# A change to a kernel

A Trainium2 kernel in Tile. Each change is traced through the code before it is run; then its result is given, and at the end why.

## The inputs

From the reference program:

~~~python
kernel_name = 'mk_gps_d2_gnn_r8_799b79'
~~~

The reference program's inputs, by name, type and shape:

~~~text
x: float32 [1250, 1024]
src: int32 [21250]
dst: int32 [21250]
L0_gnn_W: float32 [1024, 1024]
L0_gnn_b: float32 [1024]
L0_mix_Wq: float32 [1024, 1024]
L0_mix_bq: float32 [1024]
L0_mix_Wk: float32 [1024, 1024]
L0_mix_bk: float32 [1024]
L0_mix_Wv: float32 [1024, 1024]
L0_mix_bv: float32 [1024]
L0_mix_Wo: float32 [1024, 1024]
L0_mix_bo: float32 [1024]
L0_mix_projection: float32 [16, 256, 64]
L0_ffn_router_gate: float32 [1024, 8]
L0_ffn_gate_w: float32 [8, 1024, 512]
L0_ffn_up_w: float32 [8, 1024, 512]
L0_ffn_down_w: float32 [8, 512, 1024]
L1_gnn_W_self0: float32 [1024, 1024]
L1_gnn_W_neigh0: float32 [1024, 1024]
L1_gnn_b0: float32 [1024]
L1_gnn_W_self1: float32 [1024, 1024]
L1_gnn_W_neigh1: float32 [1024, 1024]
L1_gnn_b1: float32 [1024]
L1_mix_Wq: float32 [1024, 1024]
L1_mix_bq: float32 [1024]
L1_mix_Wk: float32 [1024, 1024]
L1_mix_bk: float32 [1024]
L1_mix_Wv: float32 [1024, 1024]
L1_mix_bv: float32 [1024]
L1_mix_Wo: float32 [1024, 1024]
L1_mix_bo: float32 [1024]
L1_mix_P: float32 [16, 64, 64]
L1_ffn_w12: float32 [8, 512, 1024]
L1_ffn_w3: float32 [8, 1024, 256]
L1_ffn_gate_w: float32 [8, 1024]
~~~

## The kernel

This version passes the check below. Parts that the changes do not touch are left out, as marked.

~~~python
from contextlib import ExitStack
from itertools import islice
from types import SimpleNamespace
import concourse.bass as bass
import concourse.tile as tile
from concourse import mybir
from concourse.masks import make_identity
from concourse._compat import with_exitstack
F32 = mybir.dt.float32
F32R = mybir.dt.float32r
F16 = mybir.dt.float16
BF16 = mybir.dt.bfloat16
I32 = mybir.dt.int32
U32 = mybir.dt.uint32
AF = mybir.ActivationFunctionType
OP = mybir.AluOpType
AX = mybir.AxisListType
PSUM = bass.MemoryType.PSUM
DRAM = bass.MemoryType.DRAM
P = 128
N = 1250
D = 1024
KB = D // P
T = 10
TS = [min(P, N - P * t) for t in range(T)]
TOK = [slice(P * t, P * t + TS[t]) for t in range(T)]
CHUNKS = [(0, 418), (418, 416), (834, 416)]
GROUPS = [(0, 4), (4, 8), (8, 10)]
NE = 21250
EC = NE // P
EB = 8
ADJ_D = P * 12210
HEADS = 16
F0 = 256
E = 8
I0 = 512
H1 = 256
CAP = 391
SLOTS = 392
WIDTHS = [224, 248, 272, 296, 320, 344, 368, 392]
B = 32
NI = 13
NG = 4
ROWS = NI * B
WAVES = [(0, 4), (4, 8), (8, 10)]
BLOCKS = 10
UC = 4
NU = 12
COLS = NU * UC
COUNTS = [P * (c + 1) for c in range(UC)]
WIDTHS1 = [64, 128, 192, 256, 320, 384, 448, 512]
LN_EPS = 1e-5
EXACT = 4096.0
@with_exitstack
def tile_gps(ctx: ExitStack, tc: tile.TileContext, a: dict, out: bass.AP):
    nc = tc.nc
    const = ctx.enter_context(tc.tile_pool(name="const", bufs=1))
    e = SimpleNamespace(
        wpool=ctx.enter_context(tc.tile_pool(name="weights", bufs=3)),
        small=ctx.enter_context(tc.tile_pool(name="small", bufs=3)),
        psum=ctx.enter_context(tc.tile_pool(name="psum", bufs=8, space=PSUM)))
    dram = ctx.enter_context(tc.tile_pool(name="dram", bufs=1, space=DRAM))
    ctx.enter_context(nc.allow_low_precision(reason="0/1 matrices are exact in bf16, edge counts in float32r"))
    e.ident = const.tile([P, P], F32, name="ident")
    make_identity(nc, e.ident)
    e.eps_t = const.tile([P, 1], F32, name="eps_t")
    nc.vector.memset(e.eps_t, LN_EPS)
    e.iota8 = const.tile([P, T, E], F32, name="iota8")
    nc.gpsimd.iota(e.iota8, pattern=[[0, T], [1, E]], base=0, channel_multiplier=0,
                   allow_small_or_imprecise_dtypes=True)
    e.ones_r = const.tile([P, P], F32R, name="ones_r")
    nc.vector.tensor_scalar(e.ones_r, e.ident, 0.0, 1.0, op0=OP.mult, op1=OP.add)
    e.ones = e.ones_r.bitcast(F32)
    e.dinv = const.tile([P, T], F32, name="dinv")
    e.minv = const.tile([P, T], F32, name="minv")
    e.many = const.tile([1, 1], I32, name="many")
    e.x1n_d = dram.tile([N + 1, D], F32, name="x1n_d")
    e.y_d = dram.tile([E * ROWS + 1, D], F32, name="y_d")
    e.slot_of = const.tile([P, T, 2], I32, name="slot_of")
    e.wts = const.tile([P, T, 2], F32, name="wts")
    e.adj_d = [dram.tile([ADJ_D, 1], F32, name=f"adj{i}_d") for i in range(2)]
    e.key_d = dram.tile([EC + 1, P], F32, name="key_d")
    e.x3n_d = dram.tile([N, D], F32, name="x3n_d")
    e.res_d = [dram.tile([N, D], F32, name=f"res{i}_d") for i in range(4)]
# ... lines 85 to 88 left out
def network(tc: tile.TileContext, a: dict, out: bass.AP, env: SimpleNamespace, exact: bool):
# ... lines 90 to 94 left out
    AGG = F32 if exact else F32R
    turn = [0]
    def evac(dst, src):
        turn[0] += 1
        if turn[0] % 2:
            nc.scalar.copy(dst, src)
        else:
            nc.vector.tensor_copy(dst, src)
    def bank(name):
        return psum.tile([P, 512], F32, name=name, tag="bank")
    def load_w(src, c0, name, rows=D, queue=None):
        w = wpool.tile([P, rows // P, 512], F32, name=name, tag="w")
        (queue or nc.sync).dma_start(w, src[:, c0:c0 + 512].rearrange("(k p) f -> p k f", p=P))
        return w
    def bcast(pool, src, c0, n, name, **kw):
        b = pool.tile([P, n], F32, name=name, **kw)
        nc.sync.dma_start(b, bass.AP(tensor=src.tensor, offset=src.offset + c0, ap=[[0, P], [1, n]]))
        return b
    def layernorm(dst, x, ts, last_on_act=False):
        st = small.tile([P, 2, 6], F32, name="st")
        for j in range(2):
            nc.vector.bn_stats(st[:ts, j, :], x[:, j * 512:(j + 1) * 512])
        mv = small.tile([P, 2], F32, name="mv")
        nc.vector.bn_aggr(mv[:ts], st[:ts].rearrange("p a b -> p (a b)"))
        sd = small.tile([P, 1], F32, name="sd")
        nc.scalar.activation(sd[:ts], mv[:ts, 1:2], AF.Sqrt, bias=eps_t[:ts])
        rs = small.tile([P, 1], F32, name="rs")
        nc.vector.reciprocal(rs[:ts], sd[:ts])
        if last_on_act:
            mm = small.tile([P, 1], F32, name="mm")
# ... lines 125 to 128 left out
    def transpose_rows(dst, src, t, nblk):
        ts = TS[t]
        for b0 in range(0, nblk, 4):
            pt = bank("pt")
            for b in range(4):
                nc.tensor.transpose(pt[:, b * P:b * P + ts], src[:, (b0 + b) * P:(b0 + b + 1) * P], ident[:ts, :ts])
            evac(dst[:, b0:b0 + 4, TOK[t]], pt.rearrange("p (b q) -> p b q", b=4)[:, :, :ts])
    def rows_of(xT, t, w, name, nk=KB, cols=512):
        pr = bank(name)
        for k in range(nk):
            nc.tensor.matmul(pr[:TS[t], :cols], xT[:, k, TOK[t]], w[:, k, :], start=(k == 0), stop=(k == nk - 1))
        return pr
    def parts_of(pool, shape, name):
        return [pool.tile(shape, AGG, name=name + half) for half in (("",) if exact else ("_hi", "_lo"))]
    def split(parts, src, scale=None):
        if scale is None:
            nc.scalar.copy(parts[0], src)
        else:
            nc.scalar.activation(parts[0], src, AF.Copy, scale=scale)
        if not exact:
            if scale is None:
                nc.vector.tensor_sub(parts[1], src, parts[0].bitcast(F32))
            else:
                nc.vector.scalar_tensor_tensor(parts[1], src, scale, parts[0].bitcast(F32), op0=OP.mult,
                                               op1=OP.subtract)
    def residual(pool, i, t, cols, bias):
        xr = pool.tile([P, 512], F32, name="xr", bufs=3)
        nc.sync.dma_start(xr[:TS[t]], (a["x"] if i is None else env.res_d[i])[TOK[t], cols])
        nc.gpsimd.tensor_add(xr[:TS[t]], xr[:TS[t]], bias[:TS[t]])
        return xr
    def by_width(n, widths, work):
        if len(widths) == 1:
            return work(widths[0])
        m = len(widths) // 2
        with tc.If(n <= widths[m - 1]) as cmp:
            by_width(n, widths[:m], work)
        with cmp.Else():
            by_width(n, widths[m:], work)
    s_x0 = ExitStack()
    xT = s_x0.enter_context(tc.tile_pool(name="x0T", bufs=1)).tile([P, KB, N], F32, name="x0T")
    w0 = load_w(a["L0_mix_Wk"], 0, "wk", queue=nc.scalar), load_w(a["L0_mix_Wv"], 0, "wv", queue=nc.scalar)
    def first_rows(lnp, t):
        ts = TS[t]
        xt = lnp.tile([P, D], F32, name="xt")
        nc.sync.dma_start(xt[:ts], a["x"][TOK[t], :])
        xn = lnp.tile([P, D], F32, name="xn")
        layernorm(xn[:ts], xt[:ts], ts)
        transpose_rows(xT, xn[:ts], t, KB)
    def edge_keys(edp, ew, enp):
        ezero = enp.tile([P, 407], F32, name="ezero")
# ... lines 179 to 183 left out
        for j, name in enumerate(("src", "dst")):
            ei = enp.tile([P, EC + 1], I32, name=name + "_i")
# ... lines 186 to 191 left out
            ef = enp.tile([P, EC + 1], F32, name=name + "_f")
            nc.vector.tensor_copy(ef, ei)
            ends.append(ef)
        key = edp.tile([P, EC + 1], F32, name="key")
        nc.vector.scalar_tensor_tensor(key, ends[0], float(N), ends[1], op0=OP.mult, op1=OP.add)
        for c0 in range(0, EC + 1, P):
# ... lines 198 to 200 left out
            kt = ew.tile([P, P], F32, name="keyT")
# ... lines 202 to 204 left out
    def edge_blocks(edp, ew, key):
        spare = edp.tile([P, 1], F32, name="spare")
        nc.gpsimd.iota(spare, pattern=[[0, 1]], base=N * N, channel_multiplier=1, allow_small_or_imprecise_dtypes=True)
        weight = edp.tile([P, P], F32, name="weight")
# ... lines 209 to 211 left out
        cnt = edp.tile([P, EC + 1], F32, name="cnt")
        dup = edp.tile([P, EC + 1], F32, name="dup")
        cell = edp.tile([P, EC + 1], I32, name="cell")
        for b0 in range(0, EC + 1, EB):
            n = min(EB, EC + 1 - b0)
            bs = slice(b0, b0 + n)
            row = ew.tile([P, EB, P], F32, name="keyrow")
            nc.sync.dma_start(row[:, :n, :].rearrange("p c q -> p (c q)"),
                              bass.AP(tensor=key_d.tensor, offset=key_d.offset + b0 * P, ap=[[0, P], [1, n * P]]))
            for c in range(n):
                e = b0 + c
                eq = ew.tile([P, P], BF16, name="eq")
# ... lines 224 to 226 left out
            off = ew.tile([P, EB], F32, name="off")[:, :n]
# ... lines 228 to 236 left out
    def normalized_heads(pool, w, b, dstT, before=lambda t: None):
        ready = None
        for t in range(T):
# ... lines 240 to 244 left out
            q = pool.tile([P, 512], F32, name="q")
            ready = q
            nc.vector.tensor_add(q[:ts], pr[:ts], b[:ts])
            sq = pool.tile([P, 512], F32, name="sq")
            nc.scalar.activation(sq[:ts], q[:ts], AF.Square)
            nr = small.tile([P, 8], F32, name="nr")
# ... lines 251 to 253 left out
            rn = small.tile([P, 8], F32, name="rn")
            nc.vector.reciprocal(rn[:ts], nr[:ts])
            nc.vector.tensor_mul(q[:ts].rearrange("p (h d) -> p h d", h=8), q[:ts].rearrange("p (h d) -> p h d", h=8),
                                 rn[:ts].unsqueeze(2).to_broadcast([ts, 8, 64]))
        return lambda: transpose_rows(dstT, ready[:TS[T - 1]], T - 1, 4)
    s_at0 = ExitStack()
    with tc.tile_pool(name="edges", bufs=1, side="right") as edp, \
            tc.tile_pool(name="mix0", bufs=1, side="right") as mp, \
            tc.tile_pool(name="mix0w", bufs=2, side="right") as mw:
        projT = mp.tile([P, HEADS // 2, F0], F32, name="projT")
        nc.scalar.dma_start(projT, a["L0_mix_projection"])
        kv = mp.tile([P, HEADS, 2, 65], F32, name="kv")
        with tc.tile_pool(name="mix0k", bufs=1, side="right") as kp, ExitStack() as s_edges:
            blocks = iter(())
            for half in range(2):
# ... lines 269 to 272 left out
                knT = kp.tile([P, 4, N], F32, name="knT")
                v = kp.tile([P, T, 8, 65], F32, name="v")
                nc.gpsimd.memset(v[:, :, :, 64:65], 1.0)
                if half == 0:
                    with tc.tile_pool(name="ln0", bufs=2) as lnp:
                        last = normalized_heads(mw, wk, bk, knT, before=lambda t: first_rows(lnp, t))
                else:
                    last = normalized_heads(mw, wk, bk, knT, before=lambda t: next(blocks, None))
                for t in range(T):
                    next(blocks, None)
# ... lines 283 to 288 left out
                def key_features(pair, j):
# ... lines 290 to 296 left out
                    for hh in range(2):
                        kf = kfs[2 * pair + hh, j] = kp.tile([P, 2, F0], F32, name=f"kf{hh}", bufs=6 + 2 * hh)
# ... lines 299 to 303 left out
                nj = T // 2
                coming = iter([(pair, j) for pair in range(4) for j in range(nj)])
                for h in range(8):
                    next(blocks, None)
                    for j in range(nj):
                        for step in islice(coming, nj if h + j == 0 else (h * nj + j + 1) % 2):
                            key_features(*step)
                        if j == 0:
# ... lines 312 to 320 left out
                if half == 0 and not exact:
                    ew = s_edges.enter_context(tc.tile_pool(name="edgew", bufs=2))
                    with tc.tile_pool(name="ends", bufs=1) as enp:
                        blocks = edge_blocks(edp, ew, edge_keys(edp, ew, enp))
        attnT = s_at0.enter_context(tc.tile_pool(name="attn0T", bufs=1)).tile([P, KB, N], F32, name="attn0T")
        with tc.tile_pool(name="mix0q", bufs=1, side="right") as qp:
            for half in range(2):
                wq = load_w(a["L0_mix_Wq"], half * 512, "wq")
                bq = bcast(mw, a["L0_mix_bq"], half * 512, 512, "bqk")
                qnT = qp.tile([P, 4, N], F32, name="qnT")
# ... lines 331 to 333 left out
                def features(u):
# ... lines 335 to 337 left out
                    qf = feats[u] = qp.tile([P, 2, 2, 512], F32, name="qf", bufs=2)
# ... lines 339 to 346 left out
                def attend(u):
# ... lines 348 to 351 left out
                    if g == 0:
                        ats[pair] = qp.tile([P, T, P], F32, name="at", bufs=2)
                    at = ats[pair]
                    for hh in range(2):
# ... lines 356 to 361 left out
                        for i0, i1 in ([(0, 4)] if n == 512 else [(0, 1), (1, 2)]):
                            ts = TS[t0 + i0]
                            den = small.tile([P, 4], F32, name="den")
# ... lines 365 to 368 left out
                def turned(pair):
                    at = ats.pop(pair)
                    for t0, t1 in GROUPS:
                        pt = bank("pat")
                        for i, t in enumerate(range(t0, t1)):
                            nc.tensor.transpose(pt[:, i * P:i * P + TS[t]], at[:TS[t], t, :], ident[:TS[t], :TS[t]])
                        n = sum(TS[t0:t1])
                        nc.scalar.copy(attnT[:, half * 4 + pair, t0 * P:t0 * P + n], pt[:, :n])
                last = normalized_heads(mw, wq, bq, qnT, before=lambda t: features(0) if t == T - 1 else None)
                for u in range(len(units)):
                    if u == 1:
# ... lines 380 to 387 left out
    adj = s_adj.enter_context(tc.tile_pool(name="adj", bufs=1, side="right")).tile([P, T, N], AGG, name="adj")
    with tc.tile_pool(name="wo0", bufs=1) as bp:
        tables = [d[0:N * N, :].rearrange("(s d) o -> s (d o)", d=N) for d in adj_d]
        most = bp.tile([P, T], F32, name="most")
        nc.vector.memset(most, 0.0)
        for s in range(T):
            for c0 in (0, N // 2):
                cols = slice(c0, c0 + N // 2)
                two = []
                for i in range(2):
                    two.append(bp.tile([P, N // 2], F32, name=f"table{i}", bufs=2))
# ... lines 399 to 410 left out
        if not exact:
            most1 = bp.tile([P, 1], F32, name="most1")
# ... lines 413 to 418 left out
    if not exact:
        with tc.tile_pool(name="deg", bufs=1) as dp:
            degs = dp.tile([2, N], F32, name="degs")
# ... lines 422 to 439 left out
    def loops(op):
        for s in range(T):
            own = adj[:TS[s], s, TOK[s]]
            nc.gpsimd.tensor_tensor(own, own.bitcast(F32), ident[:TS[s], :TS[s]], op=op)
    def aggregate(pa, by_node, parts, to, t0=None):
        for s in range(T):
            for i, part in enumerate(parts):
                edges = adj[:TS[s], s, to]
                feats = part[:TS[s], s, :] if by_node else part[:TS[s], s, t0]
                nc.tensor.matmul(pa, edges if by_node else feats, feats if by_node else edges,
                                 start=(s == 0 and i == 0), stop=(s == T - 1 and i == len(parts) - 1))
    def top2(pool, vals, nt):
        mx = pool.tile([P, nt, E], F32, name="mx")
        ix = pool.tile([P, nt, E], U32, name="ix")
# ... lines 454 to 456 left out
        ixf = pool.tile([P, nt, 2], F32, name="ixf")
        nc.vector.tensor_copy(ixf, ix[:, :, 0:2])
        oh = pool.tile([P, 2, nt, E], F32, name="oh")
# ... lines 460 to 463 left out
    def weigh(pool, oh, w, nt, name):
        g = pool.tile([P, nt, E], F32, name=name)
        g2 = pool.tile([P, nt, E], F32, name=name + "2")
        nc.vector.tensor_mul(g, oh[:, 0], w[:, :, 0:1].to_broadcast([P, nt, E]))
        nc.vector.tensor_mul(g2, oh[:, 1], w[:, :, 1:2].to_broadcast([P, nt, E]))
        nc.vector.tensor_add(g, g, g2)
        return g
    loops(OP.add)
    s_gcn, s_route, s_table = ExitStack(), ExitStack(), ExitStack()
    gp = s_gcn.enter_context(tc.tile_pool(name="gcn", bufs=1, side="right"))
    gw = s_gcn.enter_context(tc.tile_pool(name="gcnw", bufs=2, side="right"))
    def gcn_features(half):
        w = load_w(a["L0_gnn_W"], half * 512, "wgcn")
        b = bcast(gp, a["L0_gnn_b"], half * 512, 512, "bgcn")
        hn = parts_of(gp, [P, T, 512], "hn")
        for t in range(T):
            pr = rows_of(xT, t, w, "ph")
            split([h[:TS[t], t, :] for h in hn], pr[:TS[t]], dinv[:TS[t], t:t + 1])
        return hn, b
    def gcn_rows(t, hn, b, x, spread=False):
        pg = bank("pg")
        aggregate(pg[:TS[t]], True, hn, TOK[t])
        r = gw.tile([P, 512], F32, name="rgcn")
        nc.vector.scalar_tensor_tensor(r[:TS[t]], pg[:TS[t]], dinv[:TS[t], t:t + 1], b[:TS[t]],
                                       op0=OP.mult, op1=OP.add)
        if spread:
            nc.scalar.activation(r[:TS[t]], r[:TS[t]], AF.Relu)
            nc.gpsimd.tensor_add(x, r[:TS[t]], x)
        else:
            nc.vector.scalar_tensor_tensor(x, r[:TS[t]], 0.0, x, op0=OP.max, op1=OP.add)
    hn, b = gcn_features(0)
    for t in range(T):
        xr = gw.tile([P, 512], F32, name="xrg", bufs=3)
# ... lines 497 to 501 left out
    rp = s_route.enter_context(tc.tile_pool(name="route0", bufs=1))
    idx = rp.tile([P, E * NG], I32, name="idx")
    idx_q = rp.tile([P, 4, E * NG], I32, name="idx_q")
    taken = rp.tile([1, E], I32, name="taken")
    with tc.tile_pool(name="route0a", bufs=1) as ra, tc.tile_pool(name="route0w", bufs=2) as rw:
        zero = ra.tile([P, KB], F32, name="zero")
# ... lines 508 to 510 left out
        token = ra.tile([P, T, 2], F32, name="token")
        nc.gpsimd.iota(token, pattern=[[P, T], [0, 2]], base=1, channel_multiplier=1,
                       allow_small_or_imprecise_dtypes=True)
        slots = ra.tile([P, P], F32, name="slots")
        nc.gpsimd.iota(slots, pattern=[[1, P]], base=0, channel_multiplier=0, allow_small_or_imprecise_dtypes=True)
        quarter = ra.tile([P, 1], F32, name="quarter")
        for j in range(4):
            nc.vector.memset(quarter[j * B:(j + 1) * B], float(j))
        before = ra.tile([P, P], BF16, name="before")
# ... lines 520 to 522 left out
        rg = ra.tile([P, KB, E], F32, name="rg")
        nc.sync.dma_start(rg, a["L0_ffn_router_gate"].rearrange("(k p) e -> p k e", p=P))
        lg = ra.tile([P, T, E], F32, name="lg")
        nc.vector.memset(lg, 0.0)
        wts = env.wts
        expert = ra.tile([P, T, 2], F32, name="expert")
        g2 = ra.tile([P, T, 40], F32, name="g2")
        nc.vector.memset(g2, 0.0)
        oh2 = ra.tile([P, 2, T, 40], F32, name="oh2")
        nc.vector.memset(oh2, 0.0)
        gT = ra.tile([40, N], F32R, name="gT")
        ohT = ra.tile([40, 2, N], F32R, name="ohT")
        count = ra.tile([P, T, 2, 6], F32, name="count")
        nc.vector.memset(count, 0.0)
        counted = {}
        power = ra.tile([P, 1], F32, name="power")
        def normalise(t, xt):
            ts = TS[t]
            xn = rw.tile([P, D], F32, name="xn1")
            layernorm(xn[:ts], xt[:ts], ts, last_on_act=t < T - 1)
            if t == T - 1:
                tc.keep_in_program_order(nc.scalar.activation(power, eps_t, AF.Exp))
            nc.sync.dma_start(x1n_d[TOK[t], :], xn[:ts])
            return xn
        def logits(t, xn):
            ts = TS[t]
            xnt = rw.tile([P, KB, P], F32, name="xnt")
# ... lines 550 to 559 left out
        def choose(t0, t1):
            nt, tt = t1 - t0, slice(t0, t1)
            l = lg[:, tt, :]
            m = rw.tile([P, nt], F32, name="m")
# ... lines 564 to 571 left out
            den = rw.tile([P, nt], F32, name="dentop")
# ... lines 573 to 577 left out
            gr = rw.tile([P, nt, E], F32R, name="gr")
# ... lines 579 to 584 left out
        def turn_over(t0, t1):
            n = sum(TS[t0:t1])
            for src, dst in ((g2, gT), (oh2[:, 0], ohT[:, 0]), (oh2[:, 1], ohT[:, 1])):
                pt = bank("ptg")
                for i, t in enumerate(range(t0, t1)):
                    nc.tensor.transpose(pt[:40, i * P:i * P + TS[t]], src[:TS[t], t, :], ident[:TS[t], :TS[t]])
                nc.scalar.copy(dst[:, t0 * P:t0 * P + n], pt[:40, :n])
        def add_count(t, k, row, mask=None, op=None):
            n = row.shape[1]
            c = counted[t, k] = counted.get((t, k), -1) + 1
            junk = rw.tile([P, 512], BF16, name="junk")
            if mask is None:
                nc.vector.tensor_scalar(junk[:TS[t], :n], row, wts[:TS[t], t, k:k + 1], None, op0=op, op1=OP.add,
                                        accum_out=count[:TS[t], t, k, c:c + 1])
            else:
                nc.vector.scalar_tensor_tensor(junk[:TS[t], :n], row, wts[:TS[t], t, k:k + 1], mask, op0=OP.is_equal,
                                               op1=OP.mult, accum_out=count[:TS[t], t, k, c:c + 1])
# ... lines 602 to 615 left out
        def rank(wave):
            t0, t1 = WAVES[wave]
            for k in range(2):
                for t in range(t0):
                    compare(t, k, t0, t1)
                for t in range(t0, t1):
                    for w0, w1 in WAVES[:wave + 1]:
                        compare(t, k, w0, w1)
        ready, chosen = [], []
        for t in range(T + 2):
            if t < T:
                xt = rw.tile([P, D], F32, name="xt1", bufs=3)
# ... lines 628 to 630 left out
                nc.sync.dma_start(env.res_d[1][TOK[t], 512:], xt[:TS[t], 512:])
                ready.append(normalise(t, xt))
            if 0 < t <= T:
                logits(t - 1, ready[t - 1])
                for wave, (t0, t1) in enumerate(WAVES):
                    if t1 == t:
                        choose(t0, t1)
                        chosen.append((wave, t))
            while chosen and (chosen[0][1] < t - 1 or t == T + 1):
                wave = chosen.pop(0)[0]
# ... lines 641 to 643 left out
        tb = s_table.enter_context(tc.tile_pool(name="table", bufs=1, side="right"))
        spread = tb.tile([P, 4, P], F32, name="spread")
        nc.gpsimd.iota(spread.rearrange("p i (j r) -> p i j r", r=B), pattern=[[-B, 4], [0, 4], [-1, B]], base=0,
                       channel_multiplier=1, allow_small_or_imprecise_dtypes=True)
        above = ra.tile([P, T, 2], F32, name="above")
        nc.vector.tensor_reduce(above, count, AX.X, OP.add)
        keep = ra.tile([P, T, 2], F32, name="keep")
        nc.vector.tensor_scalar(keep, above, CAP - 0.5, None, op0=OP.is_gt)
        grp = ra.tile([P, T, 2], F32, name="grp")
# ... lines 653 to 655 left out
        place = ra.tile([P, T, 2], F32, name="place")
# ... lines 657 to 659 left out
        hit = tb.tile([P, T, 2, E * NG], F32, name="hit")
        nc.vector.tensor_tensor(hit, slots[:, :E * NG].unsqueeze(1).unsqueeze(1).to_broadcast([P, T, 2, E * NG]),
                                grp.unsqueeze(3).to_broadcast([P, T, 2, E * NG]), op=OP.is_equal)
        what = tb.tile([P, T, 2, E * NG], F32R, name="what")
        nc.vector.tensor_mul(what, hit, token.unsqueeze(3).to_broadcast([P, T, 2, E * NG]))
        at = tb.tile([P, T, 2, P], F32R, name="at_slot")
# ... lines 666 to 673 left out
        spread_r = tb.tile([P, 4, P], F32R, name="spread_r")
        nc.vector.tensor_scalar(spread_r, spread, 0.0, None, op0=OP.is_equal)
        row = ra.tile([P, E * NG], F32R, name="row")
        lone = ra.tile([P, E * NG], F32, name="lone")
# ... lines 678 to 680 left out
        full = ra.tile([P, E * NG], F32R, name="full")
# ... lines 682 to 684 left out
        took = ra.tile([1, E], F32, name="took")
# ... lines 686 to 690 left out
        four = ra.tile([P, 4, E * NG], F32, name="four")
# ... lines 692 to 694 left out
        nc.vector.scalar_tensor_tensor(above, expert, float(ROWS), above, op0=OP.mult, op1=OP.add)
# ... lines 696 to 701 left out
    rows1 = s_rows.enter_context(tc.tile_pool(name="rows1", bufs=3, side="right"))
    loops(OP.subtract)
    with s_route:
        quarters = x1n_d.rearrange("n (j f) -> (n j) f", j=4)
        with tc.tile_pool(name="moe0", bufs=1) as mp:
            def first_columns():
                xeT = mp.tile([P, KB, ROWS], F32, name="xeT", bufs=2)
                room = [mp.tile([P, NI, B, KB], F32, name=n).rearrange("p i c b -> p (i c b)") for n in ("xq", "ye")]
                for g in range(NG):
# ... lines 711 to 715 left out
                    for b0 in (0, 4):
                        pt = bank("pte")
                        for b in range(4):
                            nc.tensor.transpose(pt[:, b * P:b * P + n], xe[:n, b0 + b::KB], ident[:n, :n])
                        evac(xeT[:, b0:b0 + 4, g * P:g * P + n], pt.rearrange("p (b q) -> p b q", b=4)[:, :, :n])
                return xeT
            def rows_for(e):
                xq = mp.tile([P, NI, B, KB], F32, name="xq")
                for i in range(NI):
                    g = e * NG + i // 4
                    nc.gpsimd.indirect_dma_start(
                        out=xq[:, i].rearrange("p c b -> p (c b)"), out_offset=None, in_=quarters,
                        in_offset=bass.IndirectOffsetOnAxis(ap=idx_q[:, i % 4, g:g + 1], axis=0))
                return xq
            def columns(xq):
                xeT = mp.tile([P, KB, ROWS], F32, name="xeT", bufs=2)
                for i0 in range(0, NI, 4):
                    i1 = min(i0 + 4, NI)
                    nc.vector.transpose(xeT.rearrange("p b (i r) -> p i b r", r=B)[:, i0:i1],
                                        xq[:, i0:i1].rearrange("p i c b -> p i b c"))
                return xeT
            def weights(e):
                wg, wu = (wpool.tile([P, KB, I0], F32, name=n, tag="w") for n in ("wg", "wu"))
                for w, name in ((wg, "gate"), (wu, "up")):
                    nc.sync.dma_start(w, a[f"L0_ffn_{name}_w"][e].rearrange("(p k) f -> p k f", k=KB))
                wd = mp.tile([P, I0 // P, D], F32, name="wd")
                load = (nc.sync if e else nc.scalar).dma_start(wd, a["L0_ffn_down_w"][e].rearrange("(k p) f -> p k f", p=P))
                if e == 0:
                    tc.keep_in_program_order(load)
                return wg, wu, wd
            xeT = first_columns()
            ws = weights(0)
            number = [nc.values_load(taken[0:1, e:e + 1], min_val=0, max_val=CAP) for e in range(E)]
            for e in range(E):
                wg, wu, wd = ws
                hT = mp.tile([P, I0 // P, SLOTS], F32, name="hT")
                if e + 1 < E:
                    xq = rows_for(e + 1)
                for i in range(I0 // P):
                    ic = slice(i * P, (i + 1) * P)
                    pg, pu = bank("pgate"), bank("pup")
                    sg = mp.tile([P, SLOTS], F32, name="sg", bufs=2)
                    def product(p, w, n):
                        for k in range(KB):
                            nc.tensor.matmul(p[:, :n], w[:, k, ic], xeT[:, k, :n], start=(k == 0), stop=(k == KB - 1))
                    def gate(n):
                        product(pg, wg, n)
                        nc.scalar.activation(sg[:, :n], pg[:, :n], AF.Silu)
                    def up(n):
                        product(pu, wu, n)
                        nc.vector.tensor_mul(hT[:, i, :n], sg[:, :n], pu[:, :n])
                    by_width(number[e], WIDTHS, gate)
                    by_width(number[e], WIDTHS, up)
                    if i == 1:
                        wdb = mp.tile([P, I0 // P, KB, P], F32, name="wdb")
                        for j in range(I0 // P):
                            nc.scalar.copy(wdb[:, j], wd[:, j].rearrange("p (q b) -> p b q", b=KB))
                if e + 1 < E:
                    xeT = columns(xq)
                ye = mp.tile([P, NI, B, KB], F32, name="ye")
                for b0 in range(0, KB, 2):
                    pys = [bank("py") for _ in range(2)]
                    def down(n):
                        for b, py in enumerate(pys, b0):
                            for i in range(I0 // P):
                                nc.tensor.matmul(py[:, :n], wdb[:, i, b, :], hT[:, i, :n],
                                                 start=(i == 0), stop=(i == I0 // P - 1))
                            nc.vector.memset(py[:, n:ROWS], 0.0)
                            nc.vector.transpose(ye[:, :, :, b], py[:, :ROWS].rearrange("p (i r) -> p i r", r=B))
                    by_width(number[e], WIDTHS, down)
                for j in range(4):
                    (nc.sync if e == E - 1 and j % 2 else nc.scalar).dma_start(
                        env.y_d[e * ROWS:(e + 1) * ROWS, j * KB * B:(j + 1) * KB * B].rearrange("(i r) f -> r i f", r=B),
                        ye[j * B:(j + 1) * B].rearrange("p i c b -> p i (c b)"))
                if e + 1 < E:
                    ws = weights(e + 1)
    root = small.tile([P, 1], F32, name="root")
    tc.keep_in_program_order(nc.scalar.activation(root, eps_t, AF.Sqrt))
    s_moe = ExitStack()
    mp1 = s_moe.enter_context(tc.tile_pool(name="route1", bufs=1))
    gw = mp1.tile([P, KB, E], F32, name="gw")
    nc.sync.dma_start(gw, a["L1_ffn_gate_w"].rearrange("(k p) e -> p k e", p=P))
    sc = mp1.tile([P, T, E], F32, name="sc")
    nc.vector.memset(sc, 0.0)
    s_pick = ExitStack()
    pk = s_pick.enter_context(tc.tile_pool(name="pick1", bufs=1))
    oh = pk.tile([P, 2, T, E], F32, name="oh1")
    wts = pk.tile([P, 2, T], F32, name="wts1")
    both = pk.tile([P, T, E], BF16, name="both")
    so_far = pk.tile([P, T, E], BF16, name="so_far")
    nc.vector.memset(so_far[:, 0, :], 0.0)
    s_x1 = ExitStack()
    xT = s_x1.enter_context(tc.tile_pool(name="x1T", bufs=1)).tile([P, KB, N], F32, name="x1T")
    with tc.tile_pool(name="mix1", bufs=1) as mp:
        projT = mp.tile([P, KB, P], F32, name="proj1")
# ... lines 811 to 813 left out
        kv = mp.tile([P, KB, P], F32, name="kv1")
        nc.vector.memset(kv, 0.0)
        bqT = mp.tile([P, KB], F32, name="bqT")
        nc.sync.dma_start(bqT, a["L1_mix_bq"])
        bkT = mp.tile([P, KB], F32, name="bkT")
        nc.sync.dma_start(bkT, a["L1_mix_bk"])
        def heads_T(pool, w, b, half, pair):
            qT = pool.tile([P, N], F32, name="qT")
            for c0, n in CHUNKS:
                pq = bank("pqT")
                for k in range(KB):
                    nc.tensor.matmul(pq[:, :n], w[:, k, pair * P:(pair + 1) * P], xT[:, k, c0:c0 + n],
                                     start=(k == 0), stop=(k == KB - 1))
                nc.scalar.activation(qT[:, c0:c0 + n], pq[:, :n], AF.Identity,
                                     bias=b[:, half * 4 + pair:half * 4 + pair + 1])
            return qT
        with tc.tile_pool(name="mix1k", bufs=1) as kp:
            for half in range(2):
# ... lines 832 to 837 left out
                v = kp.tile([P, T, 512], F32, name="v1")
                s_ln = ExitStack()
                if half == 0:
                    lnp = s_ln.enter_context(tc.tile_pool(name="ln1", bufs=2))
                for t in range(T):
                    if half == 0:
                        ts = TS[t]
                        xt = rows1.tile([P, D], F32, name="xt2")
# ... lines 846 to 849 left out
                        for k in range(2):
                            yt = lnp.tile([P, D], F32, name=f"yt{k}")
# ... lines 852 to 865 left out
                kq = s_k.enter_context(tc.tile_pool(name="mix1h", bufs=2))
                for pair in range(4):
                    hp = half * 4 + pair
                    kT = heads_T(kq, wk, bkT, half, pair)
                    kf = kq.tile([P, T, P], F32, name="kf1")
# ... lines 871 to 888 left out
        with tc.tile_pool(name="attn1T", bufs=1) as ap_:
            attnT = ap_.tile([P, KB, N], F32, name="attn1T")
            with tc.tile_pool(name="mix1q", bufs=2) as qp:
                for half in range(2):
                    wq = load_w(a["L1_mix_Wq"], half * 512, "wq1")
                    for pair in range(4):
                        hp = half * 4 + pair
                        qT = heads_T(qp, wq, bqT, half, pair)
                        qfs = [qp.tile([P, 418], F32, name="qf1", bufs=4) for _ in CHUNKS]
# ... lines 898 to 905 left out
            with tc.tile_pool(name="wo1", bufs=1) as bp:
# ... lines 907 to 916 left out
    h1T = s_sage.enter_context(tc.tile_pool(name="h1T", bufs=1, side="right")).tile([P, KB, N], F32, name="h1T")
    with tc.tile_pool(name="sage0", bufs=1) as sp, tc.tile_pool(name="sage0w", bufs=2) as sw:
        b0T = sp.tile([P, KB], F32, name="b0T")
        nc.sync.dma_start(b0T, a["L1_gnn_b0"])
        mrow = sp.tile([P, N], F32, name="mrow")
        for t0, t1 in GROUPS:
            n = sum(TS[t0:t1])
            pm = bank("pmrow")
            for i, t in enumerate(range(t0, t1)):
                diag = sw.tile([P, P], F32, name="diag")
# ... lines 927 to 931 left out
        for half in range(2):
            wn = load_w(a["L1_gnn_W_neigh0"], half * 512, "wn")
            w = load_w(a["L1_gnn_W_self0"], half * 512, "ws")
            for quarter in range(2):
                q0 = quarter * 256
# ... lines 937 to 940 left out
                for f in range(2):
                    fb = half * 4 + quarter * 2 + f
                    for c0, n in CHUNKS:
# ... lines 944 to 948 left out
                        sm = sw.tile([P, 418], F32, name="sm", bufs=1)
# ... lines 950 to 953 left out
    def logits1(t, xn):
        ts = TS[t]
        xnt = pw.tile([P, KB, P], F32, name="xnt1", bufs=1)
        for b0 in (0, 4):
            pt = bank("pt3")
            for b in range(4):
                nc.tensor.transpose(pt[:, b * P:b * P + ts], xn[:ts, (b0 + b) * P:(b0 + b + 1) * P], ident[:ts, :ts])
            evac(xnt[:, b0:b0 + 4, :ts], pt.rearrange("p (b q) -> p b q", b=4)[:, :, :ts])
        pl = bank("psc")
        for k in range(KB):
            nc.tensor.matmul(pl[:ts, :E], xnt[:, k, :ts], gw[:, k, :], start=(k == 0), stop=(k == KB - 1))
        nc.vector.tensor_copy(sc[:ts, t, :], pl[:ts, :E])
    def choose1(t0, t1):
# ... lines 967 to 969 left out
        pr2 = pw.tile([P, nt, 2], F32, name="pr2")
        nc.vector.tensor_sub(pr2, mx[:, :, 0:2], mx[:, :, 0:1].to_broadcast([P, nt, 2]))
        nc.scalar.activation(pr2, pr2, AF.Exp)
        den = pw.tile([P, nt], F32, name="den1")
# ... lines 974 to 979 left out
    with tc.tile_pool(name="sage1", bufs=1) as sp, tc.tile_pool(name="pick1w", bufs=2) as pw:
        for half in range(2):
            cols = slice(half * 512, (half + 1) * 512)
            wn = load_w(a["L1_gnn_W_neigh1"], half * 512, "wn")
            w = load_w(a["L1_gnn_W_self1"], half * 512, "ws")
            b = bcast(sp, a["L1_gnn_b1"], half * 512, 512, "b1")
            pn = parts_of(sp, [P, T, 512], "pn")
# ... lines 987 to 989 left out
            if half:
                rows = wpool.tile([P, 4, D], F32, name="rows", tag="w")
# ... lines 992 to 1019 left out
    mp2 = s_moe.enter_context(tc.tile_pool(name="units1", bufs=1, side="right"))
    idx = mp2.tile([P, UC], I32, name="idx1")
    idx_q = mp2.tile([P, UC, COLS], I32, name="idx_q1")
    idx_s = mp2.tile([P, COLS], I32, name="idx_s1")
    gate = mp2.tile([P, COLS], F32, name="gate1")
    unit_e = mp2.tile([1, NU], I32, name="unit_e")
    taken = mp2.tile([1, NU], I32, name="taken1")
    with tc.tile_pool(name="cells", bufs=1) as cp:
        order = cp.tile([P, P], BF16, name="order")
# ... lines 1029 to 1031 left out
        ones_b = cp.tile([P, P], BF16, name="ones_b")
        nc.vector.memset(ones_b, 1.0)
        token1 = cp.tile([P, T], F32, name="token_1")
        nc.gpsimd.iota(token1, pattern=[[P, T]], base=1, channel_multiplier=1, allow_small_or_imprecise_dtypes=True)
        count = cp.tile([P, P], F32, name="count1")
        nc.gpsimd.iota(count, pattern=[[1, P]], base=0, channel_multiplier=0, allow_small_or_imprecise_dtypes=True)
        spread = cp.tile([P, 4, P], F32, name="spread1")
        nc.gpsimd.iota(spread.rearrange("p i (j r) -> p i j r", r=B), pattern=[[-B, 4], [0, 4], [-1, B]], base=0,
                       channel_multiplier=1, allow_small_or_imprecise_dtypes=True)
        spread_r = cp.tile([P, 4, P], F32R, name="spread1_r")
        nc.vector.tensor_scalar(spread_r, spread, 0.0, None, op0=OP.is_equal)
        quarter = cp.tile([P, 1], F32, name="quarter1")
        for j in range(4):
            nc.vector.memset(quarter[j * B:(j + 1) * B], float(j))
        steps = cp.tile([P, BLOCKS], F32, name="steps")
        nc.vector.tensor_scalar(steps, count[:, :BLOCKS], float(P), 0.5, op0=OP.mult, op1=OP.add)
        full = cp.tile([P, BLOCKS - 1], F32, name="full1")
        nc.vector.tensor_scalar(full, count[:, :BLOCKS - 1], float(P), P - 0.5, op0=OP.mult, op1=OP.add)
        run = [cp.tile([P, 16], F32, name=f"run{i}") for i in range(2)]
# ... lines 1051 to 1061 left out
        ahead = cp.tile([P, T, E], F32, name="ahead")
# ... lines 1063 to 1065 left out
        pick = cp.tile([P, 2, T, E], F32, name="pick")
        nc.vector.tensor_mul(pick, oh, ahead.unsqueeze(1).to_broadcast([P, 2, T, E]))
        rank = cp.tile([P, 2, T], F32, name="rank")
        nc.vector.tensor_reduce(rank, pick, AX.X, OP.add)
        over = cp.tile([P, 2, T, BLOCKS - 1], F32, name="over")
        nc.vector.tensor_tensor(over, rank.unsqueeze(3).to_broadcast([P, 2, T, BLOCKS - 1]),
                                full.unsqueeze(1).unsqueeze(1).to_broadcast([P, 2, T, BLOCKS - 1]), op=OP.is_gt)
        block = cp.tile([P, 2, T], F32, name="block")
        nc.vector.tensor_reduce(block, over, AX.X, OP.add)
        pos = cp.tile([P, 2, T], F32, name="pos")
        nc.vector.scalar_tensor_tensor(pos, block, -float(P), rank, op0=OP.mult, op1=OP.add)
        blocks = cp.tile([P, E, BLOCKS], F32, name="blocks")
        nc.vector.tensor_tensor(blocks, pN[:, :E].unsqueeze(2).to_broadcast([P, E, BLOCKS]),
                                steps.unsqueeze(1).to_broadcast([P, E, BLOCKS]), op=OP.is_gt)
        nb = cp.tile([P, E], F32, name="nb")
        nc.vector.tensor_reduce(nb, blocks, AX.X, OP.add)
        more = cp.tile([P, E], F32, name="more")
# ... lines 1083 to 1088 left out
        of_unit = cp.tile([1, NU, E], F32, name="of_unit")
        nc.vector.tensor_tensor(of_unit, count[0:1, :NU].unsqueeze(2).to_broadcast([1, NU, E]),
                                run[1][0:1, 8:16].unsqueeze(1).to_broadcast([1, NU, E]), op=OP.is_ge)
        its = cp.tile([1, NU], F32, name="its")
        nc.vector.tensor_reduce(its, of_unit, AX.X, OP.add)
        nc.vector.tensor_scalar(unit_e, its, E - 1.0, None, op0=OP.min)
        per = cp.tile([P, 2, E], F32, name="per")
        each = cp.tile([P, E], F32, name="each")
# ... lines 1097 to 1100 left out
        mine = cp.tile([P, 2, 2, T], F32, name="mine")
        pick2 = cp.tile([P, 2, 2 * T, E], F32, name="pick2")
# ... lines 1103 to 1106 left out
        nth = cp.tile([P, 2, T], F32, name="nth")
        nc.vector.tensor_tensor(nth, rank, room, op=OP.is_ge)
        third = cp.tile([P, 2, T], F32, name="third")
# ... lines 1110 to 1115 left out
        w_hi = cp.tile([P, 2, T], F32R, name="w_hi")
        nc.vector.tensor_copy(w_hi, wts)
        w_lo = cp.tile([P, 2, T], F32, name="w_lo")
        nc.vector.tensor_sub(w_lo, wts, w_hi.bitcast(F32))
        at = cp.tile([P, 2, T, P], F32R, name="at_pos")
        hit = cp.tile([P, 2, T, COLS], F32, name="hit_cell")
        what = cp.tile([P, 2, T, 3, COLS], F32R, name="what1")
# ... lines 1123 to 1138 left out
        row = cp.tile([P, COLS], F32R, name="row1")
        nc.vector.tensor_scalar(row, pt[:, :COLS], -1.0, 0.0, op0=OP.add, op1=OP.max)
        nc.vector.tensor_copy(idx, row[:, :UC].bitcast(F32))
        used = cp.tile([P, COLS], F32R, name="used")
# ... lines 1143 to 1145 left out
        took = cp.tile([1, NU], F32, name="took1")
# ... lines 1147 to 1151 left out
        four = cp.tile([P, UC, COLS], F32, name="four1")
# ... lines 1153 to 1155 left out
        none = cp.tile([P, COLS], F32, name="none")
# ... lines 1157 to 1163 left out
    with tc.tile_pool(name="moe1", bufs=2) as ep:
        SP, ACT = mybir.EngineType.SP, mybir.EngineType.Activation
        def load_unit(w, which, queue):
            for part, name, order in ((w[0], "w12", "e (p k) f -> p (e k) f"), (w[1], "w3", "e (k p) f -> p (e k) f")):
                tc.keep_in_program_order(queue.dma_start(
                    part, a["L1_ffn_" + name][bass.ds(which, 1)].rearrange(order, p=P)))
        def places():
            return (wpool.tile([P, KB, 2 * H1], F32, name="w12", tag="w"),
                    ep.tile([P, H1 // P, D], F32, name="w3", bufs=3))
        def expert_of(u, engine):
            return nc.values_load(unit_e[0:1, u:u + 1], engines=(engine,), min_val=0, max_val=E - 1)
        ws = places()
        load_unit(ws, expert_of(0, SP), nc.sync)
        xe = ep.tile([P, UC, D], F32, name="xe1", bufs=1)
        for c in range(UC):
# ... lines 1179 to 1181 left out
        with tc.issue_after(whole.ins):
            number = [nc.values_load(taken[0:1, u:u + 1], min_val=0, max_val=UC * P) for u in range(NU)]
        queues = [(nc.sync, SP) if u > 2 else (nc.scalar, ACT) for u in range(NU)]
        which = [None] + [expert_of(u, queues[u][1]) for u in range(1, NU)]
        def when(u, work):
            if u < 5:
                return work()
            with tc.If(number[u] >= 1):
                work()
        xeT = ep.tile([P, KB, UC * P], F32, name="xeT1")
        for c in range(UC):
            for b0 in (0, 4):
                pt = bank("pte1")
                for b in range(4):
                    nc.tensor.transpose(pt[:, b * P:(b + 1) * P], xe[:, c, b0 + b::KB], ident)
                evac(xeT[:, b0:b0 + 4, c * P:(c + 1) * P], pt.rearrange("p (b q) -> p b q", b=4))
        def fetch(u):
            xq = ep.tile([P, UC * 4, B, KB], F32, name="xq1")
            def work(n):
                for i in range(n // B):
                    nc.gpsimd.indirect_dma_start(
                        out=xq[:, i].rearrange("p c b -> p (c b)"), out_offset=None, in_=quarters3,
                        in_offset=bass.IndirectOffsetOnAxis(
                            ap=idx_q[:, i % 4, u * UC + i // 4:u * UC + i // 4 + 1], axis=0))
            when(u, lambda: by_width(number[u], COUNTS, work))
            return xq
        def units_from(u, xeT, ws, coming):
            later = u + 1 < NU
            if u + 2 < NU:
                coming.append(fetch(u + 2))
            if later:
                xq = coming.pop(0)
                xeT2 = ep.tile([P, KB, UC * P], F32, name="xeT1")
                ws2 = places()
            w12, w3 = ws
            hT = ep.tile([P, H1 // P, UC * P], F32, name="h3T")
            def turn(n):
                for c in range(n // P):
                    i0, i1 = 4 * c, 4 * c + 4
                    nc.vector.transpose(xeT2.rearrange("p b (i r) -> p i b r", r=B)[:, i0:i1],
                                        xq[:, i0:i1].rearrange("p i c b -> p i b c"))
            def unit():
                if later:
                    when(u + 1, lambda: load_unit(ws2, which[u + 1], queues[u + 1][0]))
                for i in range(H1 // P):
                    p1, p2 = bank("p1"), bank("p2")
                    sg = ep.tile([P, UC * P], F32, name="sg1")
                    def product(p, off, n):
                        for k in range(KB):
                            nc.tensor.matmul(p[:, :n], w12[:, k, off + i * P:off + (i + 1) * P], xeT[:, k, :n],
                                             start=(k == 0), stop=(k == KB - 1))
                    def gate1(n):
                        product(p1, 0, n)
                        nc.scalar.activation(sg[:, :n], p1[:, :n], AF.Silu)
                    def up1(n):
                        product(p2, H1, n)
                        m = -(-n // P) * P
                        nc.vector.tensor_mul(hT[:, i, :n], sg[:, :n], p2[:, :n])
                        if n < m:
                            nc.vector.memset(hT[:, i, n:m], 0.0)
                    by_width(number[u], WIDTHS1, gate1)
                    by_width(number[u], WIDTHS1, up1)
                if later:
                    when(u + 1, lambda: by_width(number[u + 1], COUNTS, turn))
                def down(n):
                    sent = []
                    for c in range(n // P):
                        ye = ep.tile([P, D], F32, name="ye1", bufs=6)
                        own = gate[:, u * UC + c:u * UC + c + 1]
                        for half in range(2):
                            py = bank("py1")
                            for i in range(H1 // P):
                                nc.tensor.matmul(py, hT[:, i, c * P:(c + 1) * P], w3[:, i, half * 512:(half + 1) * 512],
                                                 start=(i == 0), stop=(i == H1 // P - 1))
                            if half:
                                nc.scalar.activation(ye[:, 512:], py, AF.Copy, scale=own)
                            else:
                                nc.vector.tensor_scalar(ye[:, :512], py, own, None, op0=OP.mult)
                        add = nc.gpsimd.indirect_dma_start(
                            out=out, out_offset=bass.IndirectOffsetOnAxis(
                                ap=idx_s[:, u * UC + c:u * UC + c + 1], axis=0),
                            in_=ye, in_offset=None, bounds_check=N - 1, oob_is_err=False, compute_op=OP.add)
                        for other in sent:
                            tc.declare_no_dep(add.ins, other.ins, reason="no token is twice at an expert")
                        sent.append(add)
                by_width(number[u], COUNTS, down)
                if later and u == NU - 2:
                    units_from(u + 1, xeT2, ws2, coming)
            when(u, unit)
            if later and not (u == NU - 2):
                units_from(u + 1, xeT2, ws2, coming)
        units_from(0, xeT, ws, [fetch(1)])
    s_moe.close()
def _columns(v):
    return v.reshape(KB, P).T
def _pairs(w):
    h, f, d = w.shape
    return w.reshape(h // 2, 2, f, d).transpose(1, 3, 0, 2).reshape(2 * d, h // 2, f)
_LAYOUT = {
    "L0_mix_projection": _pairs,
    "L1_mix_P": _pairs,
    "L1_mix_Wq": lambda w: w.T,
    "L1_mix_Wk": lambda w: w.T,
    "L1_mix_Wv": lambda w: w.T,
    "L1_mix_Wo": lambda w: w.T,
    "L1_mix_bq": _columns,
    "L1_mix_bk": _columns,
    "L1_gnn_b0": _columns,
    "L1_ffn_w12": lambda w: w.transpose(0, 2, 1),
    "L1_ffn_w3": lambda w: w.transpose(0, 2, 1),
    "L1_ffn_gate_w": lambda w: w.T,
}
def kernel(**inputs):
# ... lines 1295 to 1301 left out
    for name, v in inputs.items():
# ... lines 1303 to 1305 left out
        args[name] = nc.dram_tensor(f"in_{name}_dram", v.shape, _mybir.dt.from_np(v.dtype), kind="ExternalInput").ap()
    out = nc.dram_tensor("out_0_dram", (N, D), _mybir.dt.float32, kind="ExternalOutput").ap()
# ... lines 1308 to 1312 left out
~~~

## The check

Each version is built for the chip and then run in the instruction-level simulator with its race detector on. The run must end, and the outputs must be finite and agree with the reference within bounds. A version can fail by a data race, a semaphore race, a deadlock, NaN or inf, wrong values, a read of memory that it has not written, or a refusal by the build. The simulator fills memory that was never written with NaN and refuses most reads of bytes that still belong to an earlier tile. Tile gives a tile its slot at its first write; tiles of one tag take their slots in the order in which the code first writes them, while other ready work may be reordered; a deadlock over slots is found when the kernel is built. The race detector takes semaphore waits and drains, with what follows from them, as order. Queue order serves between TensorE's matmuls and transposes, except in the row-tile case below; on another engine it does not order a compute instruction's write after an earlier compute instruction's read, whatever the distance. It also counts as data races, when nothing orders them, two engines on one PSUM bank and 32-partition quadrant, reads included; two matmuls from different row tiles of one tiling mode into one bank and quadrant; and two Pool instructions in which different Q7 cores both read or both write the same 16 partitions, the cores being counted from each operand's start partition. A wait on an engine's compute instruction covers its earlier compute instructions. Most reads of SBUF or PSUM bytes last written under another tensor's name are refused, padding included.

## Change 1, to the kernel above

~~~diff
--- before.py
+++ after.py
@@ -1207,8 +1207,6 @@
             return xq
         def units_from(u, xeT, ws, coming):
             later = u + 1 < NU
-            if u + 2 < NU:
-                coming.append(fetch(u + 2))
             if later:
                 xq = coming.pop(0)
                 xeT2 = ep.tile([P, KB, UC * P], F32, name="xeT1")
@@ -1243,6 +1241,8 @@
                     by_width(number[u], WIDTHS1, up1)
                 if later:
                     when(u + 1, lambda: by_width(number[u + 1], COUNTS, turn))
+                if u + 3 < NU:
+                    coming.append(fetch(u + 3))
                 def down(n):
                     sent = []
                     for c in range(n // P):
@@ -1270,7 +1270,7 @@
             when(u, unit)
             if later and not (u == NU - 2):
                 units_from(u + 1, xeT2, ws2, coming)
-        units_from(0, xeT, ws, [fetch(1)])
+        units_from(0, xeT, ws, [fetch(1), fetch(2)])
     s_moe.close()
 def _columns(v):
     return v.reshape(KB, P).T
~~~

### Trace

1. Hunks in order.
   - Hunk 1 removes `coming.append(fetch(u + 2))` from the head of `units_from`. It touches tag `xq1` of pool `moe1` (`bufs=2`) and the list `coming`.
   - Hunk 2 adds `coming.append(fetch(u + 3))` under `if u + 3 < NU`, inside `unit()`, after the `turn` call and before `down`. It touches the same tag, `idx_q`, `number[u + 3]` and the Pool DMA queue. No shapes change.
   - Hunk 3 starts the recursion with `[fetch(1), fetch(2)]`.

2. List traffic. At u=0 `coming` is [1,2]. The pop takes 1, and `unit` appends 3, leaving [2,3]. At u=1 the pop takes 2 and 4 is appended. At u=5 the pop takes 6, 8 is appended, and [7,8] remains. At u=8 the pop takes 9, 11 is appended, and [10,11] remains. At u=9, 12 < 12 is false; the pop takes 10. At u=10 the pop takes 11. At u=11 `later` is false, so nothing is popped. Every popped tile is the one for u+1, and `unit` is called once per u while tracing, with or without the `tc.If`. No empty pop and no wrong tile.

3. Start order. Before the change, `fetch(1)` was the argument and `fetch(2)` the first act of `units_from(0)`. Both are now arguments, in the same order, after `xeT` is filled by `evac`. Nothing differs here.

4. Slots of `xq1`. Tiles 1 and 2 take the two slots. Tile 3 needs the slot of tile 1, whose only readers are the `nc.vector.transpose` calls of `turn` in unit 0. Those stand before the new fetch, so the wait points backwards. In the middle, tile 8 needs the slot of tile 6, last read by `turn` in unit 5. At the end, tile 11 needs the slot of tile 9, last read in unit 8. Peak is two live tiles, so space is unchanged. Here the fetch stands below `turn`.

5. Could the conditional make that wait unsatisfiable? For u >= 5 `unit` runs in `with tc.If(number[u] >= 1)`. Tile 8 is then first written inside `If(number[5])`, while tile 6 was written earlier, from unit 3, and is last read inside that same `If(number[5])`. An `If` is scheduled as one discrete unit. The last reader and the new writer are both in the body, in that order, so the data dependency has no cycle. If the builder returned a slot only after the outer `If` had closed, tile 8 would wait on its own block. The printed code has relatives: `xeT2` and `ws2` are first written inside one unit's `If` and read in the next unit's. None has the last read and the reuse in one outer `If` with the old tile written outside it. This stays a risk about the builder; no printed line makes it a cycle.

6. Does the skipped case lose data? If `number[5]` is zero, `fetch(8)` is skipped. Tile 8 is read by `turn` under `when(8, ...)` inside unit 7. Units are handed out in order from `run[1]`, and existing loads of `ws2` for u+1 already sit inside `If(number[u])`. An empty unit followed by a used one would therefore already leave its weights unloaded. Part of the count computation is left out. The needed property is the one those loads require, stretched across three units through consecutive emptiness.

7. Bytes read against bytes written. `work(n)` writes `n // B` blocks of 32 rows: n=128 gives blocks 0..3. `turn(128)` reads `xq[:, 0:4]`. Both select n by `by_width(number[v], COUNTS, ...)` on the same v, so widths agree. At v=11, column `u * UC + i // 4` reaches 44+3=47, below COLS=48.

8. Neighbours on Pool. The fetch now precedes unit u's scatter-adds in `down`. It waits for Vector's `turn`, which needs tile u+1, gathered two units earlier. `down` needs `hT`, made before `turn`. No gather waits on the later scatter: gathers read `quarters3`, scatters write `out`. The Trainium skill says DMAs on one queue are not ordered by it; Tile supplies the waits between `turn`'s reads and the new gather's write, so slot reuse has its semaphore.

9. PSUM, TensorE and the `declare_no_dep` pairs are untouched: `sent` is still local to one `down` call. `number` is loaded for all u before the recursion, so no new register load appears.

10. Weighing. Indices, widths, slot order and conditional coverage agree. The riskiest new access is the gather of tile 8 into tile 6's slot inside `If(number[5])`; it is closed by `when(u + 1, lambda: by_width(number[u + 1], COUNTS, turn))` standing before it in the same body. A slot deadlock at build is the leading alternative. The forecast is a pass, with moderate confidence.

Verdict before the run: it passes the check (chance of passing: 64 in 100).

### Result

The version deadlocked.

~~~text
DeadlockException: Deadlock detected!
Tile xq1_24643 (needed by I-24295, BassTileConditionalBlock from kernel.py::1189) is waiting for a slot of tag 'xq1' (without tag= or offset=, a tile's tag is its name) of pool 'moe1' (bufs=2); all of that tag's slots are held by xq1_23444, xq1_24043.
If the tiles on a line above must be live at the same time, raise bufs= for their tag or give some of them another tag.
  line 1308, in kernel: with _tile.TileContext(nc) as tc:
~~~

## Trying a fix

Step 5 found it as a risk: line 1189 is the `tc.If` of `when`. Block 5 needs `xq1_24643` (tile 8), while `xq1_23444` and `xq1_24043` (tiles 6, 7) hold both slots; tile 6 is released only with that block. One cure is to let the fetch stand outside such blocks.

~~~diff
--- before.py
+++ after.py
@@ -1242,5 +1242,5 @@
                 if later:
                     when(u + 1, lambda: by_width(number[u + 1], COUNTS, turn))
-                if u + 3 < NU:
+                if u < 5:
                     coming.append(fetch(u + 3))
                 def down(n):
@@ -1269,4 +1269,6 @@
                     units_from(u + 1, xeT2, ws2, coming)
             when(u, unit)
+            if u >= 5 and u + 3 < NU:
+                coming.append(fetch(u + 3))
             if later and not (u == NU - 2):
                 units_from(u + 1, xeT2, ws2, coming)
~~~

Units 0 to 4 keep the fetch before `down`. From unit 5 on it follows the closed block, so tile 8 can take tile 6's slot, and tiles 9 to 11 likewise. The list still pops u+1 and no buffer is added. The late fetches stand where the kernel that passed had them. What remains open is the new order of gathers and scatters in units 0 to 4, which Tile's waits should cover. Chance of passing: 91 in 100.

The patched version passed the check.

The run confirms that fetches outside the `tc.If` of `when(u, unit)` clear the build; the patched version was not run on a chip. It cures the fault for the check, but gives up part of the change: tiles 8 to 11 are again fetched after `down`, tiles 3 to 7 before it. "Block 5 needs `xq1_24643` (tile 8)" is inferred from the code: the message names no unit.

## Why change 1 failed

The slots that a `tc.If` body needs from outside must be free before its block can be ordered, because Tile schedules an `If` and its contents as one discrete unit. In the passing kernel `fetch(u + 2)` stood outside `unit`, and took the slot of tile u, whose `turn` lay in unit u-1, before that fetch.

On a chip. The build stops while the instructions are being ordered, so no program exists and nothing reaches a chip.

The trace in hindsight. Step 5 went wrong. It stated that an `If` is one discrete unit, then concluded "The last reader and the new writer are both in the body, in that order, so the data dependency has no cycle", and named the true outcome only as a condition on the builder. Order inside the body was assumed to serve for a slot held since before the block. It also saw that none of the relatives it names has this shape, and treated that as a mere risk.

Step 4's claim that the wait "points backwards" does not save tiles 8 to 11, and its peak of two live tiles fails there too: at the entry of the block of u=5, tiles 6 and 7 hold slots and tile 8 needs a third. Step 10 repeats the error by calling the `turn` line in the same body the closing line. The list counts in step 2 are right.

To carry over. When a tile's first write is moved into a `tc.If` body, check at the block's entry that its tag has a free slot: a tile written before the block and last read inside it still holds its slot then, even if that read is coded before the new write.
